# A change to a kernel

A Trainium2 kernel in raw Bass. Each change is traced through the code before it is run; then its result is given, and at the end why.

## The inputs

From the reference program:

~~~python
kernel_name = 'mk_adaln_d2_jaxref_r4_6aed17'
~~~

The reference program's inputs, by name, type and shape:

~~~text
L0_attn_x: float32 [4, 1024, 256]
L0_attn_ln_scale: float32 [256]
L0_attn_ln_bias: float32 [256]
L0_attn_W_hidden: float32 [256, 1024]
L0_attn_b_hidden: float32 [1024]
L0_attn_W_qk: float32 [256, 128]
L0_attn_b_qk: float32 [128]
L0_attn_os_weight: float32 [2, 128]
L0_attn_os_bias: float32 [2, 128]
L0_attn_W_out: float32 [512, 256]
L0_attn_b_out: float32 [256]
L0_ffn_router_w: float32 [256, 64]
L0_ffn_router_b: float32 [64]
L0_ffn_w1: float32 [64, 256, 64]
L0_ffn_b1: float32 [64, 64]
L0_ffn_w2: float32 [64, 64, 256]
L0_ffn_b2: float32 [64, 256]
L0_ffn_sw1: float32 [2, 256, 512]
L0_ffn_sb1: float32 [2, 512]
L0_ffn_sw2: float32 [2, 512, 256]
L0_ffn_sb2: float32 [2, 256]
L0_c: float32 [4, 256]
L0_wmod: float32 [256, 1536]
L1_attn_Wq: float32 [256, 256]
L1_attn_bq: float32 [256]
L1_attn_Wk: float32 [256, 256]
L1_attn_bk: float32 [256]
L1_attn_Wv: float32 [128, 256]
L1_attn_bv: float32 [128]
L1_attn_Wqv: float32 [512, 256]
L1_attn_bqv: float32 [512]
L1_attn_Ws: float32 [1, 48]
L1_attn_bs: float32 [1]
L1_attn_Wf: float32 [256, 256]
L1_attn_bf: float32 [256]
L1_attn_Wr1: float32 [512, 256]
L1_attn_br1: float32 [512]
L1_attn_Wr2: float32 [256, 512]
L1_attn_br2: float32 [256]
L1_attn_g1: float32 [256]
L1_attn_b1: float32 [256]
L1_attn_g2: float32 [256]
L1_attn_b2: float32 [256]
L1_ffn_W_r: float32 [256, 256]
L1_ffn_W_k: float32 [256, 256]
L1_ffn_W_v: float32 [256, 256]
L1_ffn_mu_r: float32 [256]
L1_ffn_mu_k: float32 [256]
L1_c: float32 [4, 256]
L1_wmod: float32 [256, 1536]
~~~

## The kernel

This version passes the check below. Parts that the changes do not touch are left out, as marked.

~~~python
from contextlib import ExitStack
import numpy as np
import concourse.bass as bass
from concourse import mybir
F32 = mybir.dt.float32
F32R = mybir.dt.float32r
BF16 = mybir.dt.bfloat16
ACT = mybir.ActivationFunctionType
ALU = mybir.AluOpType
X_AXIS = mybir.AxisListType.X
P = 128
DIM = 256
KT = DIM // P
BATCH, SEQ = 4, 1024
TILES = SEQ // P
CHUNK = 512
CT = CHUNK // P
CHUNKS = SEQ // CHUNK
TOKENS = BATCH * SEQ
EPS = 1e-5
SHIFT_A, SCALE_A, GATE_A, SHIFT_B, SCALE_B, GATE_B = range(6)
MOD = 6 * DIM
START = 1
def at(trip, per_trip, step):
    return START + trip * per_trip + step
class Steps:
    def __init__(self, engine, semaphore):
        self.engine, self.semaphore, self.n = engine, semaphore, 0
    def one(self):
        self.n += 1
        return 1
    def wait(self, back=0):
        self.engine.wait_ge(self.semaphore, self.n - back)
    def restart(self):
        self.wait()
        self.engine.sem_clear(self.semaphore)
        self.n = 0
class Room:
# ... lines 39 to 41 left out
    def sb(self, name, shape, dt=F32):
        return self.ctx.enter_context(self.nc.sbuf_tensor(f"{self.name}_{name}", list(shape), dt))
    def ps(self, name, shape, dt=F32):
        return self.ctx.enter_context(self.nc.psum_tensor(f"{self.name}_{name}", list(shape), dt))
    def sem(self, name):
        semaphore = self.ctx.enter_context(self.nc.semaphore(f"{self.name}_{name}"))
        assert semaphore.num not in Room.retired
        Room.raised.append(semaphore)
        self.raised_here.append(semaphore)
        return semaphore
    def counter(self, name):
# ... lines 53 to 56 left out
def start_counters(engine, room):
    for counter in room.counters:
        engine.sem_inc(counter, START)
# ... lines 60 to 80 left out
class Loading:
    def __init__(self, room, name, loads, weights, staging, identity=None):
# ... lines 83 to 85 left out
        self.landed = [room.sem(f"{name}_landed{n}") for n in range(len(staging))]
# ... lines 87 to 93 left out
    def sync(self, sp):
        self.load(sp, 0, len(self.weights))
    def load(self, sp, start, end):
        for n in range(start, end):
            if n >= len(self.slots):
                sp.wait_ge(self.lo_done, n - len(self.slots) + 1)
            sp.dma_start(self.slot(n), self.weights[n][1]).then_inc(self.landed[n % len(self.slots)], 16)
    def present(self, engine):
        for n in range(len(self.weights)):
            engine.sem_inc(self.landed[n], 16)
    def small(self, engine):
        for destination, source in self.loads:
            engine.dma_start(destination, source).then_inc(self.loaded, 16)
    def scalar(self, act, start=0, end=None):
        for n in range(start, end or len(self.weights)):
            hi = self.weights[n][0][0]
            act.wait_ge(self.landed[n % len(self.slots)], 16 * (n // len(self.slots) + 1))
            act.activation(hi, self.slot(n), ACT.Copy).then_inc(self.hi_done, 1)
    def vector(self, vec, start=0, end=None):
        for n in range(start, end or len(self.weights)):
            hi, lo = self.weights[n][0]
            vec.wait_ge(self.hi_done, n + 1)
            vec.tensor_tensor(lo, self.slot(n), hi.bitcast(F32), ALU.subtract).then_inc(self.lo_done, 1)
    def gpsimd(self, pool):
        pool.memset(self.identity, 0.0).then_inc(self.zeroed, 1)
        pool.wait_ge(self.zeroed, 1)
        pool.affine_select(out=self.identity, in_=self.identity, compare_op=ALU.not_equal, fill=1.0,
                           base=0, pattern=[[-1, P]], channel_multiplier=1).then_inc(self.identity_done, 1)
    def wait_small(self, engine):
        engine.wait_ge(self.loaded, 16 * len(self.loads))
    def wait_weights(self, engine, count=None):
        engine.wait_ge(self.lo_done, count or len(self.weights))
    def wait_identity(self, engine):
        engine.wait_ge(self.identity_done, 1)
def newton_rsqrt(vec, step, y, v, scratch):
    vec.tensor_tensor(scratch, y, y, ALU.mult).then_inc(step.semaphore, step.one())
    step.wait()
    vec.tensor_tensor(scratch, scratch, v, ALU.mult).then_inc(step.semaphore, step.one())
    step.wait()
# ... lines 133 to 229 stand in the diff
        sb = self.room.sb
        self.ident = sb("ident", [P, P])
        self.hidden = self.room.pair("hidden", [P, KT, w["W_hidden"].shape[1]])
        self.qk = self.room.pair("qk", [P, KT, P])
        self.out = self.room.pair("out", [P, w["W_out"].shape[0] // P, DIM])
        self.ln_col = sb("ln_col", [P, 2, KT])
        self.gate_bias = sb("gate_bias", list(w["gate_bias"].shape))
# ... lines 237 to 242 stand in the diff
                      (self.v_bias[:], w["v_bias"].partition_broadcast(P)),
                      (self.out_bias[:], w["b_out"].partition_broadcast(P))]
        self.weights = [(cut(self.hidden, slice(None), k), w["W_hidden"][k * P:(k + 1) * P]) for k in range(KT)] + [
            (cut(self.qk, slice(None)), w["W_qk"].rearrange("(k p) n -> p k n", p=P)),
            (cut(self.out, slice(None)), w["W_out"].rearrange("(m p) n -> p m n", p=P))]
    def loading(self, ctx):
# ... lines 249 to 255 stand in the diff
    RING = 3
    T0, QK0, G0, V0, Y0 = 0, CHUNKS * KT, CHUNKS * KT + CHUNKS, CHUNKS * KT + CHUNKS + CHUNKS * HT, \
        CHUNKS * KT + CHUNKS + CHUNKS * HT + TILES
    USES = Y0 + CT
    assert USES % 2 == 0 and CT % 2 == 0 and QK0 % 2 == 0 and CHUNKS == 2
    with ExitStack() as ctx:
        room = Room(nc, ctx, "ga")
        sb, sem = room.sb, room.counter
# ... lines 264 to 278 stand in the diff
        q_tmp, k_tmp = sb("q_tmp", [P, CHUNK]), sb("k_tmp", [P, CHUNK])
        q_t, k_t = room.pair("q_t", [P, SEQ]), room.pair("k_t", [P, SEQ])
# ... lines 281 to 289 left out
        shared_ps = [room.ps(f"shared{n}", [P, 512]) for n in range(2)]
        score_ps = [room.ps(f"score{n}", [P, CHUNK]) for n in range(2)]
# ... lines 292 to 298 stand in the diff
        gate_ready = sem("gate_ready")
        v_biased, v_hi_ready, v_ready = sem("v_biased"), sem("v_hi_ready"), sem("v_ready")
# ... lines 301 to 306 left out
        vec_step = room.sem("vec_step")
        src_x = x_in.rearrange("(b t p) n -> b p t n", b=BATCH, p=P)
        src_res = x_in.rearrange("(b c t p) n -> b p c t n", b=BATCH, c=CHUNKS, p=P)
        dst_x = x_out.rearrange("(b c t p) n -> b p c t n", b=BATCH, c=CHUNKS, p=P)
# ... lines 311 to 329 left out
            else:
                pe.wait_ge(y_biased[0], at(trip, CT, u - Y0 + 1))
# ... lines 332 to 340 stand in the diff
                def trip_of(trip, first, last):
                    if not last:
                        sp.wait_ge(x_ln_used, at(trip, 1, 1))
                        sp.dma_start(x_ln[:], src_x[trip + 1]).then_inc(x_ln_in, 16)
# ... lines 345 to 349 left out
                trips(sp, trip_of)
                store(BATCH - 1, 1)
# ... lines 352 to 366 stand in the diff
                        pool.wait_ge(y_biased[c], at(batch, CT, t + 1))
                        pool.tensor_tensor(y_tmp[:, n % 2], y_tmp[:, n % 2], gate_now[:],
# ... lines 369 to 372 left out
                def trip_of(trip, first, last):
# ... lines 374 to 376 left out
                    pool.tensor_tensor(mark[:], power[:, 0:1], power[:, 0:1], ALU.mult).then_inc(marked, 1)
                    pool.tensor_copy(gate_now[:], mod[:, trip, GATE_A]).then_inc(gate_copied, 1)
                    pool.wait_ge(gate_copied, at(trip, 1, 1))
                    pool.wait_ge(marked, at(trip, 1, 1))
                    if not last:
                        rsqrt(trip + 1, 1)
                    pool.wait_ge(x_res_in, at(trip, 16, 16))
                    gate_and_add(trip, 0)
                    if not last:
                        rsqrt(trip + 1, 2)
                trips(pool, trip_of)
                gate_and_add(BATCH - 1, 1)
# ... lines 389 to 394 stand in the diff
                        if c == 0:
                            shared_free(pe, trip, Y0 + t)
# ... lines 397 to 407 left out
                def trip_of(trip, first, last):
                    pe.wait_ge(rows_ready, at(trip, 1, 1))
                    for c in range(CHUNKS):
                        for k in range(KT):
                            use = T0 + c * KT + k
                            shared_free(pe, trip, use)
                            for t in range(CT):
                                mm = pe.transpose(shared_ps[use % 2][:, t * P:(t + 1) * P],
                                                  rows[:, c * CT + t, k * P:(k + 1) * P], ident[:])
# ... lines 417 to 471 left out
            def _(act):
                def trip_of(trip, first, last):
                    for u in range(CHUNKS * KT):
# ... lines 475 to 477 left out
                        for out in (xt[:, u % 2], x_t[0][:, k, c * CHUNK:(c + 1) * CHUNK]):
                            ins = act.activation(out, shared_ps[(T0 + u) % 2][:], ACT.Identity,
                                                 bias=ln_col[:, 1, k:k + 1], scale=ln_col[:, 0, k:k + 1])
                        ins.then_inc(xt_ready, 1)
# ... lines 482 to 501 left out
                    for t in range(TILES):
                        act.wait_ge(v_biased, at(trip, TILES, t + 1))
                        for out in (v[0][:, t], v_tmp[:, t % 2]):
                            ins = act.activation(out, v_tmp[:, t % 2], ACT.Silu)
                        ins.then_inc(v_hi_ready, 1)
# ... lines 507 to 518 left out
            def _(vec):
                step = Steps(vec, vec_step)
                def normalise(index):
                    def statistics():
                        vec.wait_ge(x_ln_in, at(index, 16, 16))
                        for t in range(TILES):
                            vec.bn_stats(stats[:, t], x_ln[:, t]).then_inc(vec_step, step.one())
                    def variance():
                        step.wait()
                        for t in range(TILES):
                            vec.bn_aggr(moments[:, t], stats[:, t]).then_inc(vec_step, step.one())
                        step.wait()
                        vec.tensor_scalar(var[:], moments[:, :, 1], EPS, None, ALU.add).then_inc(var_ready, 1)
                    def deviation(n):
                        vec.wait_ge(rstd_ready, at(index, 2, n))
                        newton_rsqrt(vec, step, rstd[:], var[:], scratch[:])
                    def modulate(t):
                        step.wait()
                        ins = vec.tensor_scalar(rows[:, t], x_ln[:, t], moments[:, t, 0:1], rstd[:, t:t + 1],
                                                ALU.subtract, ALU.mult)
                        if t == TILES - 1:
                            ins.then_inc(x_ln_used, 1)
                            vec.wait_ge(x_ln_used, at(index, 1, 1))
                        else:
                            ins.then_inc(vec_step, step.one())
                            step.wait()
                        vec.tensor_tensor(rows[:, t], rows[:, t], mod[:, index, SCALE_A],
                                          ALU.mult).then_inc(vec_step, step.one())
                        step.wait()
                        vec.tensor_tensor(rows[:, t], rows[:, t], mod[:, index, SHIFT_A],
                                          ALU.add).then_inc(vec_step, step.one())
                        step.wait()
                        vec.bn_stats(stats[:, t], rows[:, t]).then_inc(vec_step, step.one())
                    def again():
                        step.wait()
                        for t in range(TILES):
                            ins = vec.tensor_scalar(rows[:, t], rows[:, t], moments[:, t, 0:1], rstd[:, t:t + 1],
                                                    ALU.subtract, ALU.mult)
                        ins.then_inc(rows_ready, 1)
# ... lines 558 to 581 stand in the diff
                        if c:
                            vec.wait_ge(y_full1, at(batch, CT, t + 1))
                        else:
# ... lines 585 to 588 left out
                def trip_of(trip, first, last):
                    for u in range(CHUNKS * KT):
                        c, k = divmod(u, KT)
                        part = (slice(None), k, slice(c * CHUNK, (c + 1) * CHUNK))
                        vec.wait_ge(xt_ready, at(trip, CHUNKS * KT, u + 1))
                        vec.tensor_tensor(x_t[1][part], xt[:, u % 2], x_t[0][part].bitcast(F32),
                                          ALU.subtract).then_inc(x_t_ready, 1)
                    if not first:
                        bias_y(trip - 1, 1)
                    for c in range(CHUNKS):
                        part = (slice(None), slice(c * CHUNK, (c + 1) * CHUNK))
                        vec.wait_ge(qk_ready, at(trip, CHUNKS, c + 1))
                        vec.wait_ge(qk_split, at(trip, CHUNKS, c))
                        for n, tmp in enumerate((q_tmp, k_tmp)):
                            vec.tensor_scalar(tmp[:], qk_act[:, c], qk_cols[:, 1 + n:2 + n], qk_cols[:, 3 + n:4 + n],
                                              ALU.mult, ALU.add).then_inc(vec_step, step.one())
                        for n, (tmp, pair) in enumerate(((q_tmp, q_t), (k_tmp, k_t))):
                            step.wait(back=1)
                            vec.tensor_copy(pair[0][part], tmp[:]).then_inc(vec_step, step.one())
                        for n, (tmp, pair) in enumerate(((q_tmp, q_t), (k_tmp, k_t))):
                            step.wait(back=1 - n)
                            vec.tensor_tensor(pair[1][part], tmp[:], pair[0][part].bitcast(F32),
                                              ALU.subtract).then_inc(qk_split if n else vec_step, 1 if n else step.one())
                    def squares(s):
# ... lines 613 to 618 left out
                        vec.tensor_tensor(attn[1][:, s % RING], square[:], attn[0][:, s % RING].bitcast(F32),
                                          ALU.subtract).then_inc(attn_ready, 1)
                    squares(0)
                    squares(1)
                    def v_low(t):
                        vec.wait_ge(v_hi_ready, at(trip, TILES, t + 1))
                        vec.tensor_tensor(v[1][:, t], v_tmp[:, t % 2], v[0][:, t].bitcast(F32),
                                          ALU.subtract).then_inc(v_ready, 1)
# ... lines 627 to 634 left out
                    def scale_og(c):
                        def low(m):
                            n = c * HT + m
                            vec.wait_ge(og_hi_ready, at(trip, CHUNKS * HT, n + 1))
                            vec.tensor_tensor(og[1][:, m], og_tmp[:, n % 2], og[0][:, m].bitcast(F32),
                                              ALU.subtract).then_inc(og_ready, 1)
# ... lines 641 to 670 left out
        self.room = room = Room(nc, ctx, "pi")
        self.x, self.x_stored = room.sb("x", [P, CT, DIM]), room.counter("x_stored")
        self.staging = room.sb("staging", [P, 3, 1024])
        self.rows = self.staging[:, 0:2].rearrange("p a n -> p (a n)").rearrange("p (t n) -> p t n", n=DIM)
        self.weights = self.staging[:, 2].rearrange("p (a n) -> p a n", a=2)
        self.stat, self.cols = room.sb("stat", [P, TILES, 2]), room.sb("cols", [P, 4, KT])
def stage_experts(nc, x_in, x_out, h_d, stat_d, mod_d, mod_cols_d, weights_d, w, project, project_w):
    EXPERTS, TOP, HID = 64, 8, 64
    PAIRS = EXPERTS * HID // P
    SHARED = 2 * 512 // P
    HIDDEN = PAIRS + SHARED
    RING, PAIR, LOW_AT = 3, 2, 33
# ... lines 683 to 687 left out
    with ExitStack() as ctx:
        room = Room(nc, ctx, "moe")
        sb, sem = room.sb, room.counter
        ident = sb("ident", [P, P])
# ... lines 692 to 699 left out
        mod = sb("mod", [P, MOD // P - SHIFT_B * KT, BATCH])
        SHIFT, SCALE, GATE = (n - SHIFT_B for n in (SHIFT_B, SCALE_B, GATE_B))
        columns = sb("columns", [P, 7, CT])
        var, rstd, scratch, power, row_max, row_sum, top_sum = (columns[:, n] for n in range(7))
        QUARTER, STAGED, GROUP = 1024, 3, 4
        pieces = []
        for g in range(HIDDEN // GROUP):
            first = g * GROUP
            from_1, from_2, start = (w["sw1"], w["sw2"], first) if first < SHARED else (w["w1"], w["w2"], first - SHARED)
            columns_of = slice(first * P, (first + GROUP) * P)
# ... lines 710 to 714 left out
        rows = x
        logits, marked = (x[:, n].rearrange("p (t e) -> p t e", t=CT) for n in range(2))
        weight = x[:, 2:4].rearrange("p a n -> p (a n)").rearrange("p (t c e) -> p t c e", t=CT, c=PAIR)
        weight_rows = x[0:EXPERTS, 0:2].rearrange("p a n -> p (a n)")
        moments = sb("moments", [P, CT, 2])
        top = sb("top", [P, CT, TOP])
        stats, moments_h = top[:, :, 0:6], top[:, :, 6:8]
# ... lines 722 to 736 left out
        loading = Loading(room, "load", [(w_r[:], w["router_w"].rearrange("(k p) n -> p k n", p=P)), (b1[:], w["b1_cols"]), (shared_b2[:], w["sb2_cols"]),
# ... lines 738 to 740 left out
        b2_in, b2_step, power_ready, small_ready = (
            room.sem("b2_in"), room.sem("b2_step"), room.sem("power_ready"), room.sem("small_ready"))
        x_in_sem, res_in = sem("x_in"), sem("res_in")
        var_ready, rstd_ready, rows_ready = sem("var_ready"), sem("rstd_ready"), sem("rows_ready")
# ... lines 745 to 755 left out
        vec_step, ahead_h, ahead_w = room.sem("vec_step"), room.sem("ahead_h"), room.sem("ahead_w")
# ... lines 757 to 768 left out
        EARLY = STAGED + 2 + 3
        def first_chunk(c):
            return isinstance(c, int) and c == 0
        with nc.Block() as block:
            @block.sync
            def _(sp):
# ... lines 775 to 785 left out
                def main(c, slot, back, prepare):
# ... lines 787 to 791 left out
                    piece = EARLY
                    for e in range(RING, PAIRS):
                        if first_chunk(c):
                            end = min(len(pieces), STAGED + 2 + (SHARED + e - RING) // 2 + 1)
                            loading.load(sp, piece, end)
                            piece = end
# ... lines 798 to 846 left out
                def end():
# ... lines 848 to 853 left out
            def _(pool):
                def rsqrt(c):
                    pool.wait_ge(var_ready, at(c, 1, 1))
                    pool.tensor_tensor(rstd, var, power, ALU.pow).then_inc(rstd_ready, 1)
# ... lines 858 to 957 left out
            def _(act):
                def turn(c, slot):
                    b = c // PER_BATCH
                    for k in range(KT):
                        act.wait_ge(turned, at(c, KT, KT))
                        for out in (xt[:, k], x_t[slot][0][:, k]):
                            ins = act.activation(out, misc_ps[k][:], ACT.Identity,
# ... lines 965 to 1015 left out
                    def normalise():
                        vec.wait_ge(rstd_ready, at(c, 1, 1))
                        newton_rsqrt(vec, step, rstd, var, scratch)
                        step.wait()
                        for t in range(CT):
                            ins = vec.tensor_scalar(rows[:, t], x[:, t], moments[:, t, 0:1], rstd[:, t:t + 1],
                                                    ALU.subtract, ALU.mult)
                        ins.then_inc(rows_ready, 1)
# ... lines 1024 to 1082 left out
                    def variance():
                        statistics(1)
                        step.wait()
                        for t in range(CT):
                            vec.bn_aggr(moments[:, t], stats[:, t]).then_inc(vec_step, step.one())
                        step.wait()
                        vec.tensor_scalar(var, moments[:, :, 1], EPS, None, ALU.add).then_inc(ln_var, 1)
                    def normalise(half):
                        vec.wait_ge(h_stored, at(c, 32, 16 * half))
                        for n in range(HALF):
                            t = half * HALF + n
                            ins = vec.tensor_scalar(h[:, n], x[:, t], moments[:, t, 0:1], rstd[:, t:t + 1],
                                                    ALU.subtract, ALU.mult)
                            if half == 0 or n < HALF - 1:
                                ins.then_inc(vec_step, step.one())
                            else:
                                ins.then_inc(x_free, 1)
# ... lines 1100 to 1204 left out
        self.room = Room(nc, ctx, "ai")
        sb = self.room.sb
# ... lines 1207 to 1209 left out
        self.max_cols, self.ident = sb("max_cols", [P, P], BF16), sb("ident", [P, P], BF16)
# ... lines 1211 to 1214 left out
        self.constants, self.const_step = self.room.sem("constants"), self.room.sem("const_step")
# ... lines 1216 to 1225 left out
        step, stack = Steps(pool, self.const_step), self.TERMS * HEAD_DIM
# ... lines 1227 to 1230 left out
        pool.affine_select(out=self.ident[:], in_=self.ident[:], compare_op=ALU.not_equal, fill=1.0, base=0,
                           pattern=[[-1, P]], channel_multiplier=1).then_inc(self.const_step, step.one())
        step.wait()
        for part in range(SPLITS):
# ... lines 1235 to 1251 left out
        room = Room(nc, ctx, "pj")
        sb, sem = room.sb, room.sem
        ident = sb("ident", [P, P])
        w_q, w_k = room.pair("w_q", [P, KT, DIM]), room.pair("w_k", [P, KT, DIM])
        w_v = room.pair("w_v", [P, KT, V_WIDTH])
        cols, values = project.cols, attention.values
        q_bias = sb("q_bias", [P, KT])
        v_bias = sb("v_bias", [P, V_WIDTH])
        mod = sb("mod", [P, 2, DIM])
        power = sb("power", [P, CT])
        loading_of = lambda pair, source: (cut(pair, slice(None)), source.rearrange("(k p) n -> p k n", p=P))
        loading = Loading(room, "load", [
            (mod[:], mod_d[1, LAST, 0:2 * DIM].rearrange("(w n) -> w n", n=DIM).partition_broadcast(P)),
        ], [loading_of(w_q, w["WqT"]), loading_of(w_k, w["WkT"])], [project.weights[:, n] for n in range(2)], ident[:])
# ... lines 1266 to 1269 left out
        fold_in, fold_step, power_ready, folded = (
            room.sem("fold_in"), room.sem("fold_step"), room.sem("power_ready"), room.sem("folded"))
# ... lines 1272 to 1309 left out
        stats, moments = sb("stats", [P, CT, 6]), sb("moments", [P, CT, 2])
        var, rstd, scratch = sb("var", [P, CT]), sb("rstd", [P, CT]), sb("scratch", [P, CT])
        h = [sb(f"h{n}", [P, TILES, DIM]) for n in range(2)]
        stat = [sb(f"stat{n}", [P, TILES, 2]) for n in range(2)]
        rows = [sb(f"rows{n}", [P, TILES, DIM]) for n in range(2)]
# ... lines 1315 to 1320 left out
        var_ready, rstd_ready, h7_ready, stat7_ready = sem("var_ready"), sem("rstd_ready"), sem("h7_ready"), sem("stat7_ready")
        rows_ready, full = sem("rows_ready"), sem("full")
# ... lines 1323 to 1326 left out
        vec_step = sem("vec_step")
# ... lines 1328 to 1384 left out
                def rsqrt(n):
                    pool.wait_ge(var_ready, n)
                    pool.tensor_tensor(rstd[:], var[:], power[:], ALU.pow).then_inc(rstd_ready, 1)
# ... lines 1388 to 1545 left out
def stage_attention(nc, inputs, attended, tail, ws_in):
# ... lines 1547 to 1552 left out
    GROUP = 3
# ... lines 1554 to 1558 left out
        room = Room(nc, ctx, "at")
        sb, sem = room.sb, room.counter
        values, q_stack, k_stack = inputs.values, inputs.q_stack, inputs.k_stack
        half_max, q_max = sb("half_max", [P, TILES, HALVES]), sb("q_max", [P, TILES])
        max_cols, ident, mask = inputs.max_cols, inputs.ident, inputs.mask
# ... lines 1564 to 1572 left out
        out_ps = [room.ps(f"out{n}", [P, 512]) for n in range(2)]
# ... lines 1574 to 1582 left out
        composed, pool_step, vec_step = sem("composed"), room.sem("pool_step"), room.sem("vec_step")
# ... lines 1584 to 1594 left out
            def at(self, per_head, step):
                return self.trip * (SLOTS * per_head) + (START + self.offset * per_head + step)
# ... lines 1597 to 1863 left out
        self.room = Room(nc, ctx, "tw")
        sb, pair = self.room.sb, self.room.pair
        hidden = w["Wr1T"].shape[1]
        self.ident = sb("ident", [P, P])
# ... lines 1868 to 1870 left out
        self.cols = sb("cols", [P, 4 * KT])
# ... lines 1872 to 1875 left out
        self.mod_cols = sb("mod_cols", [P, MOD // P, BATCH])
# ... lines 1877 to 1884 left out
    def loading(self, staging):
        return Loading(self.room, "load", self.loads, self.weights, staging, self.ident[:])
    def prepare(self, vec, scratch, high):
        step = Steps(vec, self.bias_step)
# ... lines 1889 to 1903 left out
def stage_tail(nc, attended, h_d, x_in, out_d, mod_d, w, project, attention):
# ... lines 1905 to 1910 left out
    X_SLOTS = 4
    DEPTH = 3
    uses = []
    for it in range(ALL + DEPTH):
        for kind, back, first, end in (("A", 0, 0, KT), ("C", 1, 0, KT), ("R", 3, 0, PAIRS), ("K", 3, 0, KT),
                                       ("B", 0, 0, PAIRS), ("D", 1, 0, HT // 2), ("G", 2, 0, KT),
                                       ("D", 1, HT // 2, HT), ("V", 3, 0, PAIRS), ("E", 1, 0, PAIRS)):
# ... lines 1918 to 1920 left out
    with ExitStack() as ctx:
        room = Room(nc, ctx, "tl")
        sb, sem = room.sb, room.sem
        ident, cols, mod_cols = w.ident, w.cols, w.mod_cols
# ... lines 1925 to 1937 left out
        before, mixed = sb("before", [P, 2, CHUNK]), sb("mixed", [P, 2, CHUNK])
# ... lines 1939 to 1941 left out
        gates = sb("gates", [P, 2, 2, DIM])
        stats, moments = sb("stats", [P, 2, CT, 6]), sb("moments", [P, 2, CT, 2])
        var, rstd, scratch = sb("var", [P, 2, CT]), sb("rstd", [P, 2, CT]), sb("scratch", [P, 2, CT])
        shift, power = sb("shift", [P, 2, CT]), sb("power", [P, CT])
# ... lines 1946 to 1952 left out
        var_ready, root_ready = [sem(f"var_ready{n}") for n in range(2)], [sem(f"root_ready{n}") for n in range(2)]
# ... lines 1954 to 1958 left out
        rows_hi_ready, rows_ready = sem("rows_hi_ready"), sem("rows_ready")
# ... lines 1960 to 1962 left out
        vec_step, pool_step = sem("vec_step"), sem("pool_step")
# ... lines 1964 to 1982 left out
        with nc.Block() as block:
            @block.sync
            def _(sp):
# ... lines 1986 to 1989 left out
                def load_gate(b, n):
                    which = (GATE_A, GATE_B)[n]
# ... lines 1992 to 2003 left out
                for it in range(ALL + DEPTH):
# ... lines 2005 to 2007 left out
                    done = it - DEPTH
# ... lines 2009 to 2022 left out
            def _(pool):
# ... lines 2024 to 2031 left out
                def result(c):
                    pool.wait_ge(gate_in[c // CHUNKS % 2][1], 16 * (c // CHUNKS // 2 + 1))
                    for n in range(PAIRS):
                        part = sig[:, pair_of(n)]
# ... lines 2036 to 2041 left out
                def middle(c):
                    pool.wait_ge(gate_in[c // CHUNKS % 2][0], 16 * (c // CHUNKS // 2 + 1))
                    pool.wait_ge(x_landed[c % X_SLOTS], 16 * (c // X_SLOTS + 1))
                    for n in range(PAIRS):
                        part = y[:, n]
# ... lines 2047 to 2146 left out
            def _(act):
# ... lines 2148 to 2179 left out
                def hat_rows(norm, c):
                    act.wait_ge(shift_ready[norm], c + 1)
                    wait_last(act, "CG"[norm], c - 1)
                    rows, hat, done = ((r[:, c % 2], hat1, hat1_ready), (x[:, c % X_SLOTS], hat2, hat2_ready))[norm]
# ... lines 2184 to 2194 left out
                def token_before(c, i):
                    which, k = divmod(i, KT)
# ... lines 2197 to 2201 left out
                def rows_high(c, i):
                    which, k = divmod(i, KT)
# ... lines 2204 to 2236 left out
            def _(vec):
                for which in range(2):
                    ins = vec.tensor_scalar(rest[:, which], cols[:, MU + which * KT:MU + (which + 1) * KT], -1.0, 1.0,
# ... lines 2240 to 2264 left out
                def statistics(norm, rows, ready):
# ... lines 2266 to 2273 left out
                    vec.tensor_scalar(var[:, norm], moments[:, norm, :, 1], EPS, None, ALU.add).then_inc(var_ready[norm], 1)
# ... lines 2275 to 2312 left out
                def mix(c, i):
                    which, k = divmod(i, KT)
                    n, first = 2 * KT * c + i, 1 + in_batch(c)
                    vec.wait_ge(before_ready, n + 1)
                    vec.wait_ge(rows_ready, max(0, n - 1))
# ... lines 2318 to 2320 left out
                def rows_low(c, i):
                    which, k = divmod(i, KT)
# ... lines 2323 to 2371 left out
def network(nc, x, c_t, wmod0, wmod1, ga_hidden, ga_qk, ga_out, ga_ln_cols, ga_v_bias, ga_gate_bias, ga_b_out,
            ga_qk_cols, moe_w1, moe_sw1, moe_w2, moe_sw2, router_w, router_b, moe_b1_cols, moe_sb2_cols, moe_b2,
            WqT, WkT, WvT, WqvT, qk_cols, bqv, bv, Ws, bs, WfT, Wr1T, Wr2T, W_rT, W_kT, W_vT, bf, br1, br2, tail_cols, out):
    def scratch(name, shape, dt=F32):
        return nc.dram_tensor(name + "_dram", shape, dt, kind="Internal").ap()
    mod, mod_cols = scratch("mod", [2, BATCH, MOD]), scratch("mod_cols", [P, 2, MOD // P, BATCH])
    x_ga, x_moe, h = (scratch(n, [TOKENS, DIM]) for n in ("x_ga", "x_moe", "h"))
    expert_weights, h_stat = scratch("expert_weights", [2, 64, CHUNK]), scratch("h_stat", [TOKENS, 2])
    parts = scratch("parts", [2, BATCH, SPLITS, DIM, SEQ], BF16)
    project_w = dict(WqT=WqT, WkT=WkT, WvT=WvT, WqvT=WqvT, cols=qk_cols, bqv=bqv, bv=bv, Ws=Ws, bs=bs)
    with ExitStack() as ga_ctx:
        ga = GatedAttentionWeights(nc, ga_ctx, dict(
# ... lines 2384 to 2392 stand in the diff
        stage_experts(nc, x_ga, x_moe, h, h_stat, mod, mod_cols, expert_weights, dict(
            w1=moe_w1, sw1=moe_sw1, w2=moe_w2, sw2=moe_sw2, router_w=router_w, router_b=router_b, b1_cols=moe_b1_cols,
# ... lines 2395 to 2397 left out
        stage_project(nc, h, h_stat, mod, project_w, project, attention)
        retire_semaphores(attention.room)
        with nc.sbuf_tensor("attended", [P, BATCH * TILES, DIM], F32) as attended, ExitStack() as tail_ctx:
            tail = TailWeights(nc, tail_ctx, mod_cols, dict(
                WfT=WfT, Wr1T=Wr1T, Wr2T=Wr2T, W_rT=W_rT, W_kT=W_kT, W_vT=W_vT, bf=bf, br1=br1, br2=br2, cols=tail_cols))
            stage_attention(nc, attention, attended, tail, Ws)
            retire_semaphores()
            stage_tail(nc, attended, h, x_moe, out, mod, tail, project, attention)
def kernel(**inputs):
# ... lines 2407 to 2411 left out
    ga = {name[8:]: a[name] for name in a if name.startswith("L0_attn_")}
# ... lines 2413 to 2415 left out
    hid = ga["W_out"].shape[0]
    experts = moe["w1"].shape[0]
    arrays = {
        "x": ga["x"].reshape(TOKENS, DIM),
        "c_t": np.concatenate([a["L0_c"], a["L1_c"]], 0).T,
        "wmod0": a["L0_wmod"], "wmod1": a["L1_wmod"],
        "ga_hidden": ga["W_hidden"], "ga_qk": ga["W_qk"], "ga_out": ga["W_out"],
        "ga_ln_cols": np.stack([col(ga["ln_scale"]), col(ga["ln_bias"])], 1),
        "ga_v_bias": ga["b_hidden"][:hid], "ga_gate_bias": col(ga["b_hidden"][hid:]), "ga_b_out": ga["b_out"],
# ... lines 2425 to 2449 left out
~~~

## The check

Each version is built for the chip and then run in the instruction-level simulator with its race detector on. The run must end, and the outputs must be finite and agree with the reference within bounds. A version can fail by a data race, a semaphore race, a deadlock, NaN or inf, wrong values, a read of memory that it has not written, or a refusal by the build. The simulator fills memory that was never written with NaN and refuses most reads of bytes that still belong to an earlier tile.

## Change 1, to the kernel above

~~~diff
--- before.py
+++ after.py
@@ -133,97 +133,140 @@
     vec.tensor_scalar(scratch, scratch, -0.5, 1.5, ALU.mult, ALU.add).then_inc(step.semaphore, step.one())
     step.wait()
     vec.tensor_tensor(y, y, scratch, ALU.mult).then_inc(step.semaphore, step.one())
-def stage_mod(nc, c_t, wmods, mod_d, mod_cols_d, beside=None):
-    LAYERS = 2
+def stage_mod(nc, c_t, wmods, mod_d, mod_cols_d, x_in, ga, loading):
+    LAYERS, PARTS = len(wmods), MOD // P
     with ExitStack() as ctx:
         room = Room(nc, ctx, "mod")
         c_raw, c_act = room.sb("c_raw", [P, KT, LAYERS * BATCH]), room.sb("c_act", [P, KT, LAYERS * BATCH])
         w = room.sb("w", [P, LAYERS, KT, MOD])
-        mod = room.sb("mod", [BATCH, LAYERS, MOD])
-        sign = room.sb("sign", [BATCH, 4, DIM])
-        out_ps = [room.ps(f"out{n}", [P, 512]) for n in range(MOD // 512 * LAYERS)]
-        c_in, silu_done, mod_step, mod_out = (room.sem(n) for n in ("c_in", "silu_done", "mod_step", "mod_out"))
+        cols = room.sb("cols", [P, LAYERS, PARTS, BATCH])
+        by_batch = room.sb("by_batch", [P, LAYERS, BATCH * PARTS])
+        sign = room.sb("sign", [P, 2, KT * BATCH])
+        lines = room.sb("lines", [BATCH * PARTS, LAYERS, P])
+        cols_ps = [room.ps(f"cols{layer}", [P, PARTS, BATCH]) for layer in range(LAYERS)]
+        lines_ps = [room.ps(f"lines{layer}", [BATCH * PARTS, P]) for layer in range(LAYERS)]
+        c_in, x_in_sem, silu_done, mod_step = (room.sem(n) for n in ("c_in", "x_in", "silu_done", "mod_step"))
+        first_mod_in, mod_in = room.sem("first_mod_in"), room.sem("mod_in")
         w_in = [room.sem(f"w_in{layer}") for layer in range(LAYERS)]
-        product_done, mod_ready = room.sem("product_done"), room.sem("mod_ready")
-        ident = room.sb("ident", [BATCH, BATCH])
-        cols = room.sb("cols", [P, LAYERS, MOD // P, BATCH])
-        cols_ps = room.ps("cols_ps", [P, LAYERS, MOD // P, BATCH])
-        ident_ready, cols_full, cols_ready = room.sem("ident_ready"), room.sem("cols_full"), room.sem("cols_ready")
-        PARTS = MOD // 512
+        product_done, cols_ready, by_batch_ready, lines_full, lines_ready, lines_stored, cols_stored = (
+            room.sem(n) for n in ("product_done", "cols_ready", "by_batch_ready", "lines_full", "lines_ready",
+                                  "lines_stored", "cols_stored"))
+        power_ready, var_ready, rstd_ready, x_used = (
+            room.sem(n) for n in ("power_ready", "var_ready", "rstd_ready", "x_used"))
+        x, rows, stats, moments, mod = ga.x_ln, ga.rows, ga.stats, ga.moments, ga.mod
         with nc.Block() as block:
             @block.sync
             def _(sp):
                 sp.dma_start(c_raw[:], c_t.rearrange("(k p) n -> p k n", p=P)).then_inc(c_in, 16)
                 for layer in range(LAYERS):
                     sp.dma_start(w[:, layer], wmods[layer].rearrange("(k p) n -> p k n", p=P)).then_inc(w_in[layer], 16)
-                if beside:
-                    beside.sync(sp)
-                sp.wait_ge(mod_ready, 1)
-                sp.dma_start(mod_d.rearrange("l b n -> b l n"), mod[:]).then_inc(mod_out, 16)
-                sp.wait_ge(cols_ready, 1)
-                sp.dma_start(mod_cols_d, cols[:]).then_inc(mod_out, 16)
-                sp.wait_ge(mod_out, 32)
+                sp.dma_start(x[:], x_in.rearrange("(b t p) n -> b p t n", b=BATCH, p=P)[0]).then_inc(x_in_sem, 16)
+                loading.sync(sp)
+                def store_lines(layer):
+                    sp.wait_ge(lines_ready, layer + 1)
+                    sp.dma_start(mod_d[layer].rearrange("b (n p) -> (b n) p", p=P), lines[:, layer]).then_inc(lines_stored, 16)
+                store_lines(0)
+                sp.wait_ge(lines_stored, 16)
+                for start, end, landed in ((0, 1, first_mod_in), (1, BATCH, mod_in)):
+                    sp.dma_start(mod[:, start:end], mod_d[0, start:end, 0:3 * DIM].rearrange("b (w n) -> b w n", n=DIM)
+                                 .partition_broadcast(P)).then_inc(landed, 16)
+                store_lines(1)
+                sp.wait_ge(cols_ready, LAYERS)
+                sp.dma_start(mod_cols_d, cols[:]).then_inc(cols_stored, 16)
+                sp.wait_ge(lines_stored, 32)
+                sp.wait_ge(cols_stored, 16)
+                sp.wait_ge(mod_in, 16)
             @block.gpsimd
             def _(pool):
-                if beside:
-                    beside.gpsimd(pool)
-                pool.memset(ident[:], 0.0).then_inc(ident_ready, 1)
-                pool.wait_ge(ident_ready, 1)
-                pool.affine_select(out=ident[:], in_=ident[:], compare_op=ALU.not_equal, fill=1.0, base=0,
-                                   pattern=[[-1, BATCH]], channel_multiplier=1).then_inc(ident_ready, 1)
+                pool.memset(ga.power[:], -0.5).then_inc(power_ready, 1)
+                loading.gpsimd(pool)
+                pool.wait_ge(power_ready, 1)
+                def rsqrt(n):
+                    pool.wait_ge(var_ready, n)
+                    pool.tensor_tensor(ga.rstd[:], ga.var[:], ga.power[:], ALU.pow).then_inc(rstd_ready, 1)
+                rsqrt(1)
+                loading.vector(pool)
+                rsqrt(2)
             @block.scalar
             def _(act):
                 act.wait_ge(c_in, 16)
                 act.activation(c_act[:], c_raw[:], ACT.Silu).then_inc(silu_done, 1)
-                if beside:
-                    beside.small(act)
-                    beside.scalar(act)
-                    beside.wait_small(act)
+                loading.small(act)
+                loading.scalar(act)
+                loading.wait_small(act)
             @block.tensor
             def _(pe):
                 pe.wait_ge(silu_done, 1)
+                loading.wait_identity(pe)
                 for layer in range(LAYERS):
                     pe.wait_ge(w_in[layer], 16)
                     for n in range(PARTS):
                         for k in range(KT):
-                            mm = pe.matmul(out_ps[layer * PARTS + n][0:BATCH, :],
-                                           c_act[:, k, layer * BATCH:(layer + 1) * BATCH],
-                                           w[:, layer, k, n * 512:(n + 1) * 512], start=(k == 0), stop=(k == KT - 1))
-                        mm.then_inc(product_done, 1)
-                pe.wait_ge(ident_ready, 2)
-                pe.wait_ge(mod_ready, 1)
-                for layer in range(LAYERS):
-                    for n in range(MOD // P):
-                        mm = pe.transpose(cols_ps[:, layer, n], mod[:, layer, n * P:(n + 1) * P], ident[:])
-                mm.then_inc(cols_full, 1)
+                            mm = pe.matmul(cols_ps[layer][:, n], w[:, layer, k, n * P:(n + 1) * P],
+                                           c_act[:, k, layer * BATCH:(layer + 1) * BATCH], start=(k == 0), stop=(k == KT - 1))
+                    mm.then_inc(product_done, 1)
+                    pe.wait_ge(by_batch_ready, layer + 1)
+                    pe.transpose(lines_ps[layer][:], by_batch[:, layer], ga.ident[:]).then_inc(lines_full, 1)
             @block.vector
             def _(vec):
                 step = Steps(vec, mod_step)
-                if beside:
-                    beside.vector(vec)
-                for n in range(LAYERS * PARTS):
-                    vec.wait_ge(product_done, n + 1)
-                    vec.tensor_copy(mod[:, n // PARTS, (n % PARTS) * 512:(n % PARTS + 1) * 512],
-                                    out_ps[n][0:BATCH, :]).then_inc(mod_step, step.one())
-                step.wait()
-                for layer in range(LAYERS):
+                def columns_of(layer):
+                    vec.wait_ge(product_done, layer + 1)
+                    vec.tensor_copy(cols[:, layer], cols_ps[layer][:]).then_inc(mod_step, step.one())
+                    step.wait()
+                    part = cols[:, layer].rearrange("p (w k) b -> p w (k b)", k=KT)
                     for which in (SCALE_A, SCALE_B):
-                        part = mod[:, layer, which * DIM:(which + 1) * DIM]
-                        vec.tensor_scalar(part, part, 1.0, None, ALU.add).then_inc(mod_step, step.one())
-                    for n, which in enumerate((GATE_A, GATE_B)):
-                        part = mod[:, layer, which * DIM:(which + 1) * DIM]
-                        s = sign[:, 2 * layer + n]
-                        vec.tensor_scalar(s, part, 0.0, 2.0, ALU.is_ge, ALU.mult).then_inc(mod_step, step.one())
-                        step.wait()
-                        vec.scalar_tensor_tensor(part, part, -1.0, part, ALU.mult, ALU.max).then_inc(mod_step, step.one())
-                        step.wait()
-                        vec.tensor_scalar(part, part, 0.25, None, ALU.max).then_inc(mod_step, step.one())
-                        step.wait()
-                        vec.scalar_tensor_tensor(part, s, -1.0, part, ALU.add, ALU.mult).then_inc(mod_step, step.one())
-                step.wait()
-                vec.tensor_copy(sign[:, 0, 0:1], sign[:, 0, 0:1]).then_inc(mod_ready, 1)
-                vec.wait_ge(cols_full, 1)
-                vec.tensor_copy(cols[:], cols_ps[:]).then_inc(cols_ready, 1)
+                        vec.tensor_scalar(part[:, which], part[:, which], 1.0, None, ALU.add).then_inc(mod_step, step.one())
+                    gates = [(part[:, which], sign[:, n]) for n, which in enumerate((GATE_A, GATE_B))]
+                    for gate, s in gates:
+                        vec.tensor_scalar(s, gate, 0.0, 2.0, ALU.is_ge, ALU.mult).then_inc(mod_step, step.one())
+                    step.wait()
+                    for gate, s in gates:
+                        vec.scalar_tensor_tensor(gate, gate, -1.0, gate, ALU.mult, ALU.max).then_inc(mod_step, step.one())
+                    step.wait()
+                    for gate, s in gates:
+                        vec.tensor_scalar(gate, gate, 0.25, None, ALU.max).then_inc(mod_step, step.one())
+                    step.wait()
+                    for n, (gate, s) in enumerate(gates):
+                        vec.scalar_tensor_tensor(gate, s, -1.0, gate, ALU.add, ALU.mult).then_inc(
+                            cols_ready if n else mod_step, 1 if n else step.one())
+                    step.wait()
+                    vec.wait_ge(cols_ready, layer + 1)
+                    vec.tensor_copy(by_batch[:, layer].rearrange("p (b n) -> p n b", b=BATCH),
+                                    cols[:, layer]).then_inc(by_batch_ready, 1)
+                    vec.wait_ge(lines_full, layer + 1)
+                    vec.tensor_copy(lines[:, layer], lines_ps[layer][:]).then_inc(lines_ready, 1)
+                def variance():
+                    step.wait()
+                    for t in range(TILES):
+                        vec.bn_aggr(moments[:, t], stats[:, t]).then_inc(mod_step, step.one())
+                    step.wait()
+                    vec.tensor_scalar(ga.var[:], moments[:, :, 1], EPS, None, ALU.add).then_inc(var_ready, 1)
+                def normalise(source, n, done):
+                    vec.wait_ge(rstd_ready, n)
+                    newton_rsqrt(vec, step, ga.rstd[:], ga.var[:], ga.scratch[:])
+                    step.wait()
+                    for t in range(TILES):
+                        ins = vec.tensor_scalar(rows[:, t], source[:, t], moments[:, t, 0:1], ga.rstd[:, t:t + 1],
+                                                ALU.subtract, ALU.mult)
+                    ins.then_inc(done, 1)
+                columns_of(0)
+                vec.wait_ge(x_in_sem, 16)
+                for t in range(TILES):
+                    vec.bn_stats(stats[:, t], x[:, t]).then_inc(mod_step, step.one())
+                variance()
+                columns_of(1)
+                normalise(x, 1, x_used)
+                vec.wait_ge(x_used, 1)
+                vec.wait_ge(first_mod_in, 16)
+                for which, op in ((SCALE_A, ALU.mult), (SHIFT_A, ALU.add)):
+                    vec.tensor_tensor(rows[:], rows[:], mod[:, 0, which].unsqueeze(1).to_broadcast([P, TILES, DIM]),
+                                      op).then_inc(mod_step, step.one())
+                    step.wait()
+                for t in range(TILES):
+                    vec.bn_stats(stats[:, t], rows[:, t]).then_inc(mod_step, step.one())
+                variance()
+                normalise(rows, 2, x_used)
 class GatedAttentionWeights:
     def __init__(self, nc, ctx, w):
         self.nc, self.room = nc, Room(nc, ctx, "gw")
@@ -237,6 +280,10 @@
         self.qk_cols = sb("qk_cols", [P, 5])
         self.v_bias = sb("v_bias", [P, w["v_bias"].shape[0]])
         self.out_bias = sb("out_bias", [P, DIM])
+        self.mod = sb("mod", [P, BATCH, 3, DIM])
+        self.x_ln, self.rows = sb("x_ln", [P, TILES, DIM]), sb("rows", [P, TILES, DIM])
+        self.stats, self.moments = sb("stats", [P, TILES, 6]), sb("moments", [P, TILES, 2])
+        self.var, self.rstd, self.scratch, self.power = (sb(n, [P, TILES]) for n in ("var", "rstd", "scratch", "power"))
         self.loads = [(self.ln_col[:], w["ln_cols"]),
                       (self.gate_bias[:], w["gate_bias"]),
                       (self.qk_cols[:], w["qk_cols"]),
@@ -249,7 +296,7 @@
         staging = Room(self.nc, ctx, "gw_load").sb("staging", [P, len(self.weights), 1024])
         return Loading(self.room, "load", self.loads, self.weights, [staging[:, n] for n in range(len(self.weights))],
                        self.ident[:])
-def stage_gated_attention(nc, x_in, x_out, mod_d, w):
+def stage_gated_attention(nc, x_in, x_out, w):
     HID, QK = 512, P
     HT = HID // P
     STEPS = CHUNKS * TILES
@@ -264,15 +311,10 @@
         ident, ln_col, gate_bias, qk_cols, v_bias, out_bias = (
             w.ident, w.ln_col, w.gate_bias, w.qk_cols, w.v_bias, w.out_bias)
         w_hidden, w_qk, w_out = w.hidden, w.qk, w.out
-        mod = sb("mod", [P, BATCH, 3, DIM])
-        mod_in = room.sem("mod_in")
-        x_ln = sb("x_ln", [P, TILES, DIM])
-        rows = sb("rows", [P, TILES, DIM])
+        mod, x_ln, rows, stats, moments = w.mod, w.x_ln, w.rows, w.stats, w.moments
+        var, rstd, scratch, power = w.var, w.rstd, w.scratch, w.power
         x_res = sb("x_res", [P, CHUNKS, CT, DIM])
-        stats, moments = sb("stats", [P, TILES, 6]), sb("moments", [P, TILES, 2])
-        var, rstd, scratch = sb("var", [P, TILES]), sb("rstd", [P, TILES]), sb("scratch", [P, TILES])
         gate_now, mark = sb("gate_now", [P, DIM]), sb("mark", [P, 1])
-        power = sb("power", [P, TILES])
         xt = sb("xt", [P, 2, CHUNK])
         x_t = room.pair("x_t", [P, KT, SEQ])
         qk_act = sb("qk_act", [P, CHUNKS, CHUNK])
@@ -292,7 +334,7 @@
         o_ps = [room.ps(f"o{n}", [P, CHUNK]) for n in range(HT)]
         x_ln_in, x_ln_used, x_res_in, x_stored = sem("x_ln_in"), sem("x_ln_used"), sem("x_res_in"), sem("x_stored")
         var_ready, rstd_ready, rows_ready = sem("var_ready"), sem("rstd_ready"), sem("rows_ready")
-        constants, gate_copied, marked = room.sem("constants"), sem("gate_copied"), sem("marked")
+        gate_copied, marked = sem("gate_copied"), sem("marked")
         shared_full = sem("shared_full")
         xt_ready, x_t_ready = sem("xt_ready"), sem("x_t_ready")
         qk_ready, qk_split = sem("qk_ready"), sem("qk_split")
@@ -332,9 +374,6 @@
         with nc.Block() as block:
             @block.sync
             def _(sp):
-                sp.dma_start(x_ln[:], src_x[0]).then_inc(x_ln_in, 16)
-                sp.dma_start(mod[:], mod_d[0, :, 0:3 * DIM].rearrange("b (w n) -> b w n", n=DIM)
-                             .partition_broadcast(P)).then_inc(mod_in, 16)
                 def store(batch, c):
                     sp.wait_ge(x_ready, at(batch, TILES, CT * (c + 1)))
                     sp.dma_start(dst_x[batch, :, c], x_res[:, c]).then_inc(x_stored, 16)
@@ -352,15 +391,10 @@
                 sp.wait_ge(x_stored, at(BATCH, 16 * CHUNKS, 0))
             @block.gpsimd
             def _(pool):
-                pool.memset(power[:], -0.5).then_inc(constants, 1)
                 clear_retired(pool)
-                pool.wait_ge(constants, 1)
                 def rsqrt(index, n):
                     pool.wait_ge(var_ready, at(index, 2, n))
                     pool.tensor_tensor(rstd[:], var[:], power[:], ALU.pow).then_inc(rstd_ready, 1)
-                rsqrt(0, 1)
-                rsqrt(0, 2)
-                pool.wait_ge(mod_in, 16)
                 def gate_and_add(batch, c):
                     for t in range(CT):
                         n = c * CT + t
@@ -389,6 +423,8 @@
             @block.tensor
             def _(pe):
                 start_counters(pe, room)
+                for counter, signalled in ((x_ln_in, 16), (x_ln_used, 1), (var_ready, 2), (rstd_ready, 2), (rows_ready, 1)):
+                    pe.sem_inc(counter, signalled)
                 def project(batch, c, trip):
                     pe.wait_ge(og_ready, at(batch, CHUNKS * HT, HT * (c + 1)))
                     for t in range(CT):
@@ -558,24 +594,6 @@
                     return ([statistics, variance, lambda: deviation(1)]
                             + [lambda t=t: modulate(t) for t in range(TILES)]
                             + [variance, lambda: deviation(2), again])
-                def modulate_all():
-                    step.wait()
-                    for t in range(TILES):
-                        ins = vec.tensor_scalar(rows[:, t], x_ln[:, t], moments[:, t, 0:1], rstd[:, t:t + 1],
-                                                ALU.subtract, ALU.mult)
-                    ins.then_inc(x_ln_used, 1)
-                    vec.wait_ge(x_ln_used, at(0, 1, 1))
-                    vec.wait_ge(mod_in, 16)
-                    for which, op in ((SCALE_A, ALU.mult), (SHIFT_A, ALU.add)):
-                        vec.tensor_tensor(rows[:], rows[:], mod[:, 0, which].unsqueeze(1).to_broadcast([P, TILES, DIM]),
-                                          op).then_inc(vec_step, step.one())
-                        step.wait()
-                    for t in range(TILES):
-                        vec.bn_stats(stats[:, t], rows[:, t]).then_inc(vec_step, step.one())
-                first_pieces = normalise(0)
-                for piece in first_pieces[:3] + [modulate_all] + first_pieces[3 + TILES:]:
-                    piece()
-                step.restart()
                 def bias_y(batch, c):
                     for t in range(CT):
                         n = c * CT + t
@@ -2384,9 +2402,9 @@
             W_hidden=ga_hidden, W_qk=ga_qk, W_out=ga_out, ln_cols=ga_ln_cols, v_bias=ga_v_bias,
             gate_bias=ga_gate_bias, b_out=ga_b_out, qk_cols=ga_qk_cols))
         with ExitStack() as loading_ctx:
-            stage_mod(nc, c_t, [wmod0, wmod1], mod, mod_cols, ga.loading(loading_ctx))
+            stage_mod(nc, c_t, [wmod0, wmod1], mod, mod_cols, x, ga, ga.loading(loading_ctx))
         retire_semaphores()
-        stage_gated_attention(nc, x, x_ga, mod, ga)
+        stage_gated_attention(nc, x, x_ga, ga)
     retire_semaphores()
     with ExitStack() as project_ctx, ExitStack() as attention_ctx:
         project = ProjectInputs(nc, project_ctx)
~~~

### Trace

1. The hunks in order, without judgement.
- `stage_mod` body: products now go to `cols_ps[layer]` [128,12,4], transposes to `lines_ps[layer]` [48,128]. It adds `by_batch`, `lines` and `sign` [P,2,8], the load of `x_ln`, two `mod` loads, and the whole layer norm of batch 0. `loading.vector` moves to `pool`.
- `GatedAttentionWeights`: gains `mod`, `x_ln`, `rows`, `stats`, `moments`, `var`, `rstd`, `scratch`, `power`.
- `stage_gated_attention`: drops `mod_d`, takes those buffers from `w`, and drops `mod_in` and `constants`.
- `sp` and `pool` there: drop the first loads, the memset of `power`, `rsqrt(0, 1)`, `rsqrt(0, 2)` and the `mod_in` wait.
- `pe` there: adds `sem_inc` for five counters.
- `vec` there: drops `modulate_all`, the batch 0 pieces and `step.restart()`.
- `network`: calls adapted.

2. Shapes of the product. MOD=1536, so PARTS=12. `pe.matmul(cols_ps[layer][:, n], w[:, layer, k, n*P:(n+1)*P], c_act[:, k, ...])` has K=128, M=128, N=4, and gives `w.T @ c`: partition p, column b is output n*128+p of batch b. For n=0 and n=11 the slices are 0:128 and 1408:1536. Each two-matmul group closes before the next starts, so a bank-wide clear of the written bits by `start` touches no open sum. `cols` [P,2,12,4] has the layout of `mod_cols` [P,2,12,4]. This closes.

3. Gate and scale views. `"p (w k) b -> p w (k b)", k=KT` gives [P,6,8]; w=1 and 4 are the scales, 2 and 5 the gates. `sign[:, n]` is [P,8] and matches. The sequence is is_ge times 2, max(-g, g), max 0.25, (s-1)*g, as before. Can `by_batch` read an unfinished gate? Gate 0's last op raises `mod_step`, gate 1's raises `cols_ready`, and both `step.wait()` and `vec.wait_ge(cols_ready, layer + 1)` stand before the copy. Layer 1 reuses `sign` only after those waits.

4. Transposition to rows. The output view `"p (b n) -> p n b"` puts (n,b) at b*12+n. The transpose gives row b*12+n, column p. `mod_d[layer].rearrange("b (n p) -> (b n) p")` is 48 rows of 128, row b*12+n. For b=3, n=11 the row is 47 on both sides. The identity is 128x128 for a 128-partition input and is built by `loading.gpsimd(pool)`; `loading.wait_identity(pe)` precedes its use.

5. Is there a cycle in `stage_mod`? `sp` issues c, both w, x and four weights; with four slots the test `n >= len(self.slots)` never holds. `pool` builds the identity before waiting for `var_ready` 1. `pe` layer 0 raises `product_done` 1, `vec` raises `by_batch_ready` 1, `pe` transposes and raises `lines_full` 1, and `vec` raises `lines_ready` 1. `sp` stores, waits 16 and loads `mod`. `vec` meanwhile takes statistics, raises `var_ready` 1, runs `columns_of(1)` (product 2 needs only w and `by_batch_ready` 1), and waits `rstd_ready` 1. `pool` then runs four subtractions whose `hi_done` comes from `act`, which waits only for landed loads, then `rsqrt(2)`. No cycle.

6. DMA semaphores. `lines_stored` gets its second 16 only after `sp.wait_ge(lines_stored, 16)`; the later wait for 32 is exact. `first_mod_in`, `mod_in`, `x_in_sem` and `cols_stored` carry one DMA each. The `mod` loads read `mod_d[0]` after its store has landed, which is the wait that the Trainium skill's page "DMA: Bandwidth & Descriptors" asks for. The layer 1 store writes `mod_d[1]`, other bytes.

7. The layer norm. `variance()` waits for all `bn_stats`, then all `bn_aggr`, then writes `var`. Does `newton_rsqrt` read `var` safely? `pool` waited for `var_ready`, and `vec` waits for `rstd_ready`, so the write is done. The second `rsqrt` overwrites `rstd` after `x_used` 1 was waited, so the row operations that read it are complete. `vec.wait_ge(first_mod_in, 16)` precedes the read of `mod[:, 0]`. Each of the two broadcast operations is followed by `step.wait()`. The second `normalise` works in place on `rows`, after `bn_stats` was waited.

8. The last row operation raises `x_used` to 2 and nobody in this block waits for it. Is `rows` complete for the next block's `pe`? The old code handed persistent `hi`/`lo` weights over the same block boundary, but its chains ended in waits by `sp`. Here the handover rests on the end of `nc.Block` draining the engines; the deciding code is not printed. Separate blocks also reuse the SBUF of `w` and staging, so some boundary ordering is needed there already. This remains a small doubt.

9. `loading.vector(pool)`: both inputs and the output are SBUF, which GpSimd may touch. `pool` keeps program order, and every `lo` precedes `rsqrt(2)`, whose result `vec` waits for. A partition stays with one Q7 core, and the subtraction reads what `act` wrote behind `hi_done`. The float32r output on this engine is not ruled out by the Trainium skill.

10. PSUM banks. `cols0`, `cols1` take 192 bytes each and `lines0`, `lines1` 512 bytes each. Were raw tensors packed without bank padding, all four would lie in one 2 KiB bank. Then `vec.tensor_copy(lines[:, layer], lines_ps[layer][:])` for layer 0 would be unordered with `pe`'s layer 1 matmuls, which wait only for `w_in[1]`. The page "PSUM — Partial Sum Buffer" makes that a collision even at other addresses. With a bank per tensor, four banks are used and nothing meets: `cols_ps[0]` is read before `by_batch_ready` lets `pe` go on. The allocator's granularity is not in the printed lines, so this stays a risk and not a finding.

11. Counters in the attention stage. `pe` gives START=1, then 16,1,2,2,1: `x_ln_in` 17, `x_ln_used` 2, `var_ready` 3, `rstd_ready` 3, `rows_ready` 2. `sp` trip 0 waits `at(0,1,1)`=2 on `x_ln_used`, met only after `pe` has raised `x_ln_in` to 17. Its DMA makes 33 = `at(1,16,16)`. `pool` waits `at(1,2,1)`=4: 3 plus one from `vec`; `rstd_ready` likewise is 4. `rows_ready` for trip 0 is `at(0,1,1)`=2, and trip 1 needs 3. Each wait needs every increment before it. In trip 2, index 3 waits `var_ready` at 1+6+2=9: 3 plus six from trips 0 to 2. These agree.

12. Removed lines and their waits. `step.restart()` left n=0 and the semaphore at 0; a fresh `vec_step` starts the same. `power` is set in `stage_mod` behind `power_ready`. `mod` is fully landed through `sp.wait_ge(mod_in, 16)` and the `first_mod_in` wait. `x_ln` may be overwritten by trip 0's load, since its reads ended at `x_used` 1. Buffers mostly move from one room to another; `stage_mod` holds about 100 KiB per partition, far from the limit. Semaphore numbering after retirement lies in left-out lines.

13. Weighing: no count, shape or order fails on the printed lines. The riskiest new access is the handover of `rows` to the next block, together with the small PSUM tensors beside layer 1's matmuls. The first is closed by the block boundary, the second only if tensors get their own banks. The forecast is a pass, with a PSUM bank conflict as the chief alternative.

Verdict before the run: it passes the check (chance of passing: 77 in 100).

### Result

The version passed the check. It also gave the right result on a Trainium2 chip.

## Why change 1 passed

A near version failed with a semaphore race:

~~~text
SemaphoreRace: DVE (I-252) waits for semaphore $113 mod_mod_in >= 16, which can be met by SP (I-63) (incremented it to 16) and also by SP (I-64) (incremented it to 32): on hardware the wait may pass after either.
~~~

From that version to this one:

~~~diff
--- before.py
+++ after.py
@@ -146,6 +146,6 @@
         cols_ps = [room.ps(f"cols{layer}", [P, PARTS, BATCH]) for layer in range(LAYERS)]
         lines_ps = [room.ps(f"lines{layer}", [BATCH * PARTS, P]) for layer in range(LAYERS)]
-        c_in, x_in_sem, silu_done, mod_step, mod_in = (
-            room.sem(n) for n in ("c_in", "x_in", "silu_done", "mod_step", "mod_in"))
+        c_in, x_in_sem, silu_done, mod_step = (room.sem(n) for n in ("c_in", "x_in", "silu_done", "mod_step"))
+        first_mod_in, mod_in = room.sem("first_mod_in"), room.sem("mod_in")
         w_in = [room.sem(f"w_in{layer}") for layer in range(LAYERS)]
         product_done, cols_ready, by_batch_ready, lines_full, lines_ready, lines_stored, cols_stored = (
@@ -168,7 +168,7 @@
                 store_lines(0)
                 sp.wait_ge(lines_stored, 16)
-                for start, end in ((0, 1), (1, BATCH)):
+                for start, end, landed in ((0, 1, first_mod_in), (1, BATCH, mod_in)):
                     sp.dma_start(mod[:, start:end], mod_d[0, start:end, 0:3 * DIM].rearrange("b (w n) -> b w n", n=DIM)
-                                 .partition_broadcast(P)).then_inc(mod_in, 16)
+                                 .partition_broadcast(P)).then_inc(landed, 16)
                 store_lines(1)
                 sp.wait_ge(cols_ready, LAYERS)
@@ -176,5 +176,5 @@
                 sp.wait_ge(lines_stored, 32)
                 sp.wait_ge(cols_stored, 16)
-                sp.wait_ge(mod_in, 32)
+                sp.wait_ge(mod_in, 16)
             @block.gpsimd
             def _(pool):
@@ -259,5 +259,5 @@
                 normalise(x, 1, x_used)
                 vec.wait_ge(x_used, 1)
-                vec.wait_ge(mod_in, 16)
+                vec.wait_ge(first_mod_in, 16)
                 for which, op in ((SCALE_A, ALU.mult), (SHIFT_A, ALU.add)):
                     vec.tensor_tensor(rows[:], rows[:], mod[:, 0, which].unsqueeze(1).to_broadcast([P, TILES, DIM]),
~~~

The change moves the layer norm of batch 0 into `stage_mod`, where `mod` now arrives in two DMAs: `mod[:, 0:1]`, which `vec` needs at once, and `mod[:, 1:BATCH]`, which only the next block reads. `sp` issues both without a wait between them. The place that could most easily break is the wait of `vec` before it multiplies `rows` by `mod[:, 0, which]`.

In the near version both DMAs raised `mod_in` by 16 and `vec` waited for 16. The message names exactly that: the wait of DVE (I-252) "can be met by SP (I-63)" and "also by SP (I-64)". The Trainium skill's page "DMA: Bandwidth & Descriptors" gives the chip's side: a DMA's increment is made of separate engine completions, so two DMAs in flight on one semaphore can fill the count before the first has landed. `vec` could then read rows of `mod[:, 0]` that had not arrived.

Here `.then_inc(landed, 16)` raises `first_mod_in` for the first load and `mod_in` for the second. `vec.wait_ge(first_mod_in, 16)` therefore means one whole transfer. `sp.wait_ge(mod_in, 16)` holds `sp` in the block until the second has landed. `lines_stored` does carry two DMAs, but its second starts only after `sp.wait_ge(lines_stored, 16)`.

The trace in hindsight. The forecast was right. Step 6 decided it: one DMA each on `first_mod_in` and `mod_in`, and the intermediate wait on `lines_stored`. Step 10 did not name this semaphore as the risk, and step 13 ranked "the handover of `rows`" as riskiest, though the wait on `first_mod_in` is where the near version broke.
Step 12 forms no total for "`stage_mod` holds about 100 KiB per partition", but a recount bears it out: `w` takes 2*2*1536*4 = 24576 bytes, `x_ln` and `rows` 8192 each, `mod` 12288, staging 16384, the hi/lo weights 26624 (hidden 16384, qk 2048, out 8192) and `ident` 512, which is 96768 bytes before the small tensors and biases.

To carry over. When one load is split so that a consumer can start on its first part, give each part in flight its own semaphore, or wait for the first before issuing the second.
